# A change to a kernel

A Trainium2 kernel in raw Bass. Each change is traced through the code before it is run; then its result is given, and at the end why.

## The inputs

From the reference program:

~~~python
kernel_name = 'mk_metaformer_d1_conv_nchw512_r4_4e329b'
~~~

The reference program's inputs, by name, type and shape:

~~~text
x: float32 [4, 128, 32, 32]
L0_conv_w_scale1: float32 [32, 128, 1, 1]
L0_conv_gn1_g: float32 [32]
L0_conv_gn1_b: float32 [32]
L0_conv_w_cata: float32 [9, 32, 3, 3]
L0_conv_w_catb: float32 [9, 32, 3, 3]
L0_conv_w_catc: float32 [9, 32, 3, 3]
L0_conv_w_catd: float32 [9, 32, 3, 3]
L0_conv_w_scale2: float32 [32, 160, 1, 1]
L0_conv_gn2_g: float32 [32]
L0_conv_gn2_b: float32 [32]
L0_conv_w_scale3: float32 [128, 32, 1, 1]
L0_conv_gn3_g: float32 [128]
L0_conv_gn3_b: float32 [128]
L0_ffn_gate_w: float32 [8, 128]
L0_ffn_w1: float32 [8, 512, 128]
L0_ffn_b1: float32 [8, 512]
L0_ffn_w2: float32 [8, 128, 512]
L0_ffn_b2: float32 [8, 128]
~~~

## The kernel

This version passes the check below. Parts that the changes do not touch are left out, as marked.

~~~python
from contextlib import ExitStack
import concourse.bass as bass
import numpy as np
from concourse import mybir
from concourse.alu_op_type import AluOpType as ALU
ACT = mybir.ActivationFunctionType
F32 = mybir.dt.float32
F16 = mybir.dt.float16
I32 = mybir.dt.int32
U32 = mybir.dt.uint32
AX_X = mybir.AxisListType.X
P = 128
B, C, HH, WW = 4, 128, 32, 32
HW = HH * WW
T = B * HW
CI = 32
KK = 9
# ... lines 18 to 20 left out
WP = HH + 2 * PAD
HALF = HW // 2
RH = HH // 2
PT = HW // P
# ... lines 25 to 33 stand in the diff
SF = 2.0 ** 12
COLS = {}
def _cols():
# ... lines 37 to 51 stand in the diff
    base = COLS["ident"][0]
    def put(name, value, rows=P):
        a, b = COLS[name]
        c32[:rows, a - base:b - base] = value
    put("ident", np.eye(P))
    put("avg", 1.0 / C)
    put("group", np.kron(np.eye(C // 4), np.full((4, 4), 0.25)))
    fold = np.zeros((2, P // 2, B * KK))
    for pair in range(2):
        for w in range(2):
# ... lines 62 to 80 stand in the diff
    with ctx:
        def sb(name, shape, dt=F32):
            return ctx.enter_context(nc.sbuf_tensor(name, shape, dt))
        def sem(name):
            return ctx.enter_context(nc.semaphore(name))
        X = sb("X", [P, T])
# ... lines 87 to 93 stand in the diff
        WCB = sb("WCB", [P, KK, ND, P // 2], F16)
        W2B = sb("W2B", [P, 5, P])
        W3Z = sb("W3Z", [P, B, P])
        MV = sb("MV", [P, 4, HW])
        MSQ, VAR, LOG = MV[:, 0, :], MV[:, 1, :], MV[:, 2:4, :]
        Z = sb("Z", [P, HW])
        RX = sb("RX", [P, 2 * WP * WP])
        XD = RX[:, 0:WP * WP].rearrange("p (h w) -> p h w", w=WP)
        XP = [RX[:, (2 + i) * WP * WP // 2:(3 + i) * WP * WP // 2].bitcast(F16).rearrange("p (h w) -> p h w", w=WP)
# ... lines 103 to 105 left out
        XTL = RX[:, 0:TT * (C + E)].rearrange("p (t n) -> p t n", t=TT)
        st = sb("st", [P, 2, 6])
        aff = sb("aff", [P, 16])
        FE = sb("FE", [P, 2, PT * B * KK])
# ... lines 110 to 116 stand in the diff
        NROW = C
        XN = SCR[:, TT * C:TT * C + TT * NROW].rearrange("p (t n) -> p t n", n=NROW)
        XSQ = PR[:, 0:T // HW, :].rearrange("p a n -> p (a n)")
        Y2 = Z
        Y3_BANK = (0, 2, 6, 0)
        TOKEN_BANK = (5, 2, 3)
        OHN = 16
        OHR = SCR[:, 0:TT * C].bitcast(F16).rearrange("p (m r n) -> p m r n", r=P, n=OHN)
        OHQ = PR[:, :, :].rearrange("p a n -> p (a n)")[:, 0:3 * TT * NQ].bitcast(F16).rearrange(
            "p (m v q n) -> p m v q n", v=3, q=NQ, n=OHN)
        WIDE = RX[:, TT * (C + E):2 * WP * WP].bitcast(F16)
        IOTA_R = WIDE[:, 0:P * OHN].rearrange("p (r n) -> p r n", n=OHN)
        YIN = SCR[:, 0:2 * TT * C].rearrange("p (j t c) -> p j t c", j=2, c=C)
        CMB = PR[:, 0:2, :].rearrange("p s (i n) -> p s i n", n=C)
        OUT = PR[:, 2:4, :]
        st3 = sb("st3", [P, B, 2, 6])
        mv3 = sb("mv3", [P, 10, B])
        st4 = sb("st4", [P, TT, 6])
        ts = sb("ts", [P, 4, TT])
        gw = sb("gw", [P, 9, TT])
# ... lines 137 to 160 stand in the diff
        def prm_(name):
            a, b = COLS[name]
            return prm[:, a:b]
        def k16_(name):
            a, b = C16[name]
            return k16[:, a:b]
        def bank(i, n=512):
            return PS[:, i, 0:n]
        def banks2(i):
            return PS[:, i:i + 2, :].rearrange("p a n -> p (a n)")
# ... lines 171 to 194 left out
        oh_done, ohp_done, wide_done, gscale_done = sem("oh_done"), sem("ohp_done"), sem("wide_done"), sem("gscale_done")
# ... lines 196 to 201 left out
        tstat_done, tvar_done, tstd_done, taff_done = sem("tstat_done"), sem("tvar_done"), sem("tstd_done"), sem("taff_done")
        xn_done, rows_out = sem("xn_done"), [sem(f"rows_out{b}") for b in range(B)]
        gsub_done, gexp_done = sem("gsub_done"), sem("gexp_done")
        mask_done, rank_done = sem("mask_done"), sem("rank_done")
# ... lines 206 to 218 stand in the diff
        dve_step, pool_step = sem("dve_step"), sem("pool_step")
        out_done = [sem(f"out_done{b}") for b in range(B)]
        pool_held = sem("pool_held")
        PLAN = ('SsDssEsss', 'SsDssEsss', 'SsDssEsss', 'SPsPsDsPE')
# ... lines 223 to 241 left out
                if kind == "P":
                    ACCUMULATE.append((2 * n + 3 + h, d, n, h))
                if n % KK == KK - 1:
                    ACCUMULATE.append((2 * n + h + (14 if d < ND - 1 else 4), d, "S", h))
# ... lines 246 to 260 stand in the diff
            sp.dma_start(prm[:, :], small).then_inc(small_in, 16)
            for b in (1, 3):
                sp.dma_start(X[:, b * HW:(b + 1) * HW], x[b]).then_inc(x_in[b], 16)
            sp.dma_start(WALL[:, 0:E // 2, :], experts[:, 0:E // 2, :]).then_inc(w_in[0], 16)
            for b in range(B):
                sp.wait_ge(xn_done, PT * (b + 1))
                sp.dma_start(xr[b * HW:(b + 1) * HW, :].rearrange("(i p) n -> p i n", p=P),
                             XN[:, b * PT:(b + 1) * PT, :]).then_inc(rows_out[b], 16)
# ... lines 269 to 279 stand in the diff
                    sp.dma_start(out[b][:, h * HALF:(h + 1) * HALF],
                                 OUT[:, b % 2, h * HALF:(h + 1) * HALF]).then_inc(out_done[b], 16)
            for b in range(B):
                sp.wait_ge(out_done[b], 32)
        @block.gpsimd
        def _(pool):
# ... lines 286 to 288 left out
            for d in range(ND):
                for n in range(d * KK, (d + 1) * KK):
                    if PLAN[d][n % KK] == "s":
# ... lines 292 to 294 left out
                        nc.gpsimd.tensor_tensor(SUM2[:, d % 2, :], SUM2[:, d % 2, :], product_buffer(n),
                                                ALU.add).then_inc(ring_used, 1)
            steps = [0]
            def chain(ins):
                steps[0] += 1
                ins.then_inc(pool_step, 1)
                pool.wait_ge(pool_step, steps[0])
            def token_variance(b):
# ... lines 303 to 310 left out
                nc.gpsimd.tensor_scalar(ts[:, 1, s], ts[:, 1, s], 1.0 / C, LN_T_EPS, ALU.mult,
                                        ALU.add).then_inc(tvar_done, 1)
# ... lines 313 to 315 left out
                nc.gpsimd.tensor_tensor(nb[:, s], ts[:, 2, s], rN[:, s], ALU.mult).then_inc(taff_done, 1)
            pool.wait_ge(logit_done, ND)
            nc.gpsimd.tensor_copy(IOTA_R, k16_("iota").unsqueeze(2).to_broadcast([P, P, OHN])).then_inc(wide_done, 1)
            s = slice(HW, 2 * HW)
            pool.wait_ge(r3_done, 2)
            nc.gpsimd.tensor_tensor(X[:, s], X[:, s], R3[:, 1, :], ALU.add).then_inc(x1_done[1], 1)
# ... lines 322 to 324 left out
            nc.gpsimd.tensor_tensor(gw[:, 2, :], gw[:, 2, :], rN, ALU.mult).then_inc(gscale_done, 1)
            pool.wait_ge(gexp_done, 1)
            nc.gpsimd.tensor_scalar(gw[:, 4, :], gw[:, 3, :], 1.0, None, ALU.add).then_inc(gscale_done, 1)
            pool.wait_ge(gates_done, 1)
            nc.gpsimd.tensor_tensor(gates[:, 1, :], gw[:, 3, :], gates[:, 0, :], ALU.mult).then_inc(gates_done, 1)
            for b in range(B):
                pool.wait_ge(rows_out[b], 16)
            def gather(q):
                if q >= NR and q % 2 == 0:
                    pool.wait_ge(xt_done, (q - NR) // 2 + 1)
                    pool.sem_inc(pool_held, 1)
                nc.gpsimd.indirect_dma_start(GX[:, q % NR, :], None, xr, bass.IndirectOffsetOnAxis(
                    ap=dsti[:, 1, q:q + 1].bitcast(U32), axis=0)).then_inc(g_in[q % NR], 16)
            def scatter(q):
                if q % 2 == 0:
# ... lines 340 to 357 stand in the diff
            def inverse_std(out_, var, done):
                steps[0] += 1
                nc.scalar.activation(out_, var, ACT.Ln).then_inc(ln_done, 1)
                act.wait_ge(ln_done, steps[0])
                nc.scalar.activation(out_, out_, ACT.Exp, scale=-0.5).then_inc(done, 1)
            nc.scalar.preload_act_table_set("natural_log_exp_and_others")
            for b in (0, 2):
                act.dma_start(X[:, b * HW:(b + 1) * HW], x[b]).then_inc(x_in[b], 16)
            act.dma_start(k16[:, :], c16).then_inc(c16_in, 16)
            act.dma_start(WALL[:, E // 2:E, :], experts[:, E // 2:E, :]).then_inc(w_in[1], 16)
            for b in range(B):
                act.wait_ge(x_in[b], 16)
                nc.scalar.activation(XSQ[:, b * HW:(b + 1) * HW], X[:, b * HW:(b + 1) * HW],
                                     ACT.Square).then_inc(xsq_done, 1)
            for h in range(2):
                act.wait_ge(mean_done, h + 1)
                nc.scalar.activation(MSQ[:, h * HALF:(h + 1) * HALF], bank(h), ACT.Square).then_inc(mean2_done, 1)
# ... lines 375 to 382 left out
            nc.scalar.activation(XD[(slice(None),) + inner], plane(Z[:, :]), ACT.Relu,
                                 bias=aff[:, 5:6], scale=aff[:, 4:5]).then_inc(xd_done, 1)
            r = HI[1]
            nc.scalar.activation(XP[1][(r,) + inner], plane(Z[r, :]), ACT.Relu,
                                 bias=aff[r, 7:8], scale=aff[r, 6:7]).then_inc(xh_done, 1)
            def evacuate_logits(d):
# ... lines 389 to 391 left out
                for h in range(2):
                    nc.scalar.activation(LOG[:, d % 2, h * HALF:(h + 1) * HALF], PS[:, h, :],
                                         ACT.Copy, scale=1.0 / (SX * SW)).then_inc(log_done, 1)
            def exponential(d):
# ... lines 396 to 398 left out
                nc.scalar.activation(FHL[:, d, :, 0], FE[:, d % 2, :], ACT.Copy).then_inc(fhi_done, 1)
            def evacuate_filters(d):
                act.wait_ge(ft_done, d + 1)
                nc.scalar.activation(FT[0:8 * KK, d, :], PS[0:8 * KK, 5, :].bitcast(F16), ACT.Copy).then_inc(ftc_done, 1)
# ... lines 403 to 409 left out
            nc.scalar.activation(Y2[:, :], banks2(6), ACT.Relu, bias=aff[:, 5:6], scale=aff[:, 4:5]).then_inc(y2_done, 1)
            def relu3(images):
                part = slice(images[0], images[-1] + 1)
# ... lines 413 to 415 left out
                for b in images:
                    nc.scalar.activation(R3[:, b, :], banks2(Y3_BANK[b]), ACT.Relu,
                                         bias=mv3[:, 8, b:b + 1], scale=mv3[:, 7, b:b + 1]).then_inc(r3_done, 1)
            def evacuate_tokens(b, groups=range(PT // 2)):
                for g in (b * PT // 2 + i for i in groups):
                    act.wait_ge(tok_done, g + 1)
                    nc.scalar.activation(XTL[:, 2 * g:2 * g + 2, :].rearrange("p a n -> p (a n)"),
                                         PS[:, TOKEN_BANK[g % 3], 0:2 * (C + E)], ACT.Copy).then_inc(tokc_done, 1)
# ... lines 424 to 426 left out
            def token_norm(b, tiles=range(PT)):
                act.wait_ge(taff_done, b + 1)
                for t in (b * PT + i for i in tiles):
                    nc.scalar.activation(XN[:, t, 0:C], XTL[:, t, 0:C], ACT.Identity, bias=nb[:, t:t + 1],
                                         scale=rN[:, t:t + 1]).then_inc(xn_done, 1)
# ... lines 432 to 437 left out
            for i in range(PT // 2):
# ... lines 439 to 444 left out
            nc.scalar.activation(gw[:, 3, :], gw[:, 2, :], ACT.Exp).then_inc(gexp_done, 1)
            act.wait_ge(gscale_done, 2)
            nc.scalar.activation(gw[:, 4, :], gw[:, 4, :], ACT.Ln).then_inc(gexp_done, 1)
            act.wait_ge(gexp_done, 2)
# ... lines 449 to 477 stand in the diff
                        t = b * PT + h * PT // 2 + i
                        last = nc.scalar.activation(GY[:, (n % 2) * PT // 2 + i, :], YIN[:, 0, t, :], ACT.Copy,
                                                    scale=gates[:, 0, t:t + 1])
                    last.then_inc(gated_done, 1)
        @block.vector
        def _(dve):
            steps = [0]
            def chain(ins):
# ... lines 486 to 491 stand in the diff
            dve.wait_ge(wmean_done, 1)
            nc.vector.tensor_tensor(WC1[:, :], prm_("w1"), bank(7, CI), ALU.subtract).then_inc(wc_ready, 1)
            nc.vector.tensor_tensor(RG[:, P:P + E], prm_("gate"), PS[:, 7, CI:CI + E], ALU.subtract).then_inc(wc_ready, 1)
            chain(nc.vector.tensor_scalar(WCS[:, 0, :], prm_("wcat"), SW, None, ALU.mult))
            chain(nc.vector.scalar_tensor_tensor(WCS[:, 1, :], prm_("wcat"), SW, WCS[:, 0, :], ALU.mult, ALU.subtract))
            dve.wait_ge(zero_done, 6)
            for b in range(B):
# ... lines 499 to 503 left out
                w2 = prm_("w2").rearrange("p (s o) -> p s o", s=5)
                nc.vector.tensor_copy(W2B[rows, 0, b * CI:(b + 1) * CI], w2[rows, 0, :]).then_inc(w2b_ready, 1)
                nc.vector.tensor_scalar(W2B[rows, 1:5, b * CI:(b + 1) * CI], w2[rows, 1:5, :], 1.0 / SF, None,
                                        ALU.mult).then_inc(w2b_ready, 1)
                nc.vector.tensor_copy(W3Z[rows, b, :], prm_("w3")[rows, :]).then_inc(w3z_ready, 1)
            for h in range(2):
# ... lines 510 to 512 left out
                nc.vector.scalar_tensor_tensor(VAR[:, s], bank(4 + h), LN_C_EPS, MSQ[:, s], ALU.add,
                                               ALU.subtract).then_inc(var_done, 1)
# ... lines 515 to 522 left out
            nc.vector.tensor_scalar(aff[:, 1:2], aff[:, 1:2], GN_EPS, None, ALU.add).then_inc(gvar_done, 1)
# ... lines 524 to 527 left out
            nc.vector.tensor_scalar(aff[:, 6:8], aff[:, 4:6], SX, None, ALU.mult).then_inc(gaff_done, 1)
# ... lines 529 to 531 left out
            for i in range(2):
# ... lines 533 to 535 left out
                nc.vector.scalar_tensor_tensor(XP[i][(LO[i],) + inner], XD[r], SX, XP[i][r], ALU.mult,
                                               ALU.subtract).then_inc(xl_done, 1)
            def softmax(d, step):
# ... lines 539 to 541 left out
                if step == 0:
                    dve.wait_ge(tlog_done, d + 1)
                    nc.vector.tensor_reduce(m, tl, AX_X, ALU.max).then_inc(fmax_done, 1)
                if step == 1:
                    dve.wait_ge(fmax_done, d + 1)
                    nc.vector.tensor_tensor(fe, tl, wide, ALU.subtract).then_inc(fsub_done, 1)
                if step == 2:
                    dve.wait_ge(fexp_done, d + 1)
                    nc.vector.tensor_reduce(m, fe, AX_X, ALU.add).then_inc(fsum_done, 1)
# ... lines 551 to 553 left out
                if step == 4:
                    dve.wait_ge(frec_done, d + 1)
                    nc.vector.scalar_tensor_tensor(fe, fe, SF, wide, ALU.mult, ALU.mult).then_inc(fn_done, 1)
                if step == 5:
                    dve.wait_ge(fhi_done, d + 1)
                    nc.vector.tensor_tensor(FHL[:, d, :, 1], FE[:, d % 2, :], FHL[:, d, :, 0], ALU.subtract).then_inc(fhl_done, 1)
            for step in range(6):
                softmax(0, step)
            for n in range(NPR):
# ... lines 563 to 573 left out
                for h in range(2):
# ... lines 575 to 577 left out
                    nc.vector.tensor_tensor(plane(buffer[:, h * HALF:(h + 1) * HALF]),
                                            tap_view(XD, DILS[d], k, h * RH, RH),
                                            plane(bank(FB_BANK[(2 * n + h) % 3])), ALU.mult).then_inc(prod_done, 1)
                if kind == "E":
                    dve.wait_ge(prod_done, 2 * n + 2)
                    nc.vector.tensor_tensor(SUM1[:, d % 2, :], SUM1[:, d % 2, :], OWN, ALU.add).then_inc(own_used, 1)
# ... lines 584 to 587 left out
            nc.vector.tensor_scalar(aff[:, 1:2], aff[:, 1:2], GN_EPS, None, ALU.add).then_inc(gn2v_done, 1)
# ... lines 589 to 591 left out
            nc.vector.tensor_tensor(aff[:, 5:6], gn[:, 3:4], aff[:, 5:6], ALU.subtract).then_inc(gn2a_done, 1)
            def channel_stats(b):
                dve.wait_ge(y3_done, b + 1)
                for h in range(2):
                    last = nc.vector.bn_stats(st3[:, b, h, :], bank(Y3_BANK[b] + h))
                chain(last)
                chain(nc.vector.bn_aggr(mv3[:, 0:2, b], st3[:, b, :, :].rearrange("p a b -> p (a b)")))
            def channel_squares(a, b):
                m = mv3[:, :, a:b]
                chain(nc.vector.tensor_tensor(m[:, 2, :], m[:, 0, :], m[:, 0, :], ALU.mult))
                nc.vector.tensor_tensor(m[:, 1, :], m[:, 1, :], m[:, 2, :], ALU.add).then_inc(gs_done, b - a)
            def group_norm3(a, b):
# ... lines 604 to 607 left out
                nc.vector.scalar_tensor_tensor(m[:, 4, :], m[:, 3, :], GN_EPS, m[:, 4, :], ALU.add,
                                               ALU.subtract).then_inc(gn3v_done, b - a)
# ... lines 610 to 612 left out
                nc.vector.tensor_scalar(m[:, 8, :], m[:, 8, :], -1.0, gn[:, 5:6], ALU.mult,
                                        ALU.add).then_inc(gn3a_done, b - a)
            def residual(b):
                s = slice(b * HW, (b + 1) * HW)
                dve.wait_ge(r3_done, b + 1)
                nc.vector.tensor_tensor(X[:, s], X[:, s], R3[:, b, :], ALU.add).then_inc(x1_done[b], 1)
            def token_stats(b):
                for i in range(PT):
                    if i % 2 == 0:
                        dve.wait_ge(tokc_done, (b * PT + i) // 2 + 1)
                    last = nc.vector.bn_stats(st4[:, b * PT + i, :], XTL[:, b * PT + i, 0:C])
                last.then_inc(tstat_done, 1)
# ... lines 625 to 640 left out
            zeros, sl = g8[:, 5, :], g8[:, 0, :]
            before = flat8[:, 6 * E * TT:7 * E * TT + 1]
            def choose(a, b):
# ... lines 644 to 647 left out
                def largest(L, top, first, onehot):
# ... lines 649 to 651 left out
                    chain(nc.vector.tensor_reduce(first[:, a:b], code[:, a:b, :], AX_X, ALU.min))
                    chain(nc.vector.tensor_tensor(onehot[:, a:b, :], code[:, a:b, :], wide(first), ALU.is_equal))
                dve.wait_ge(tokc_done, b // 2)
                raw = XTL[:, a:b, C:C + E]
                largest(raw, gw[:, 1, :], gw[:, 6, :], oh1)
                chain(nc.vector.scalar_tensor_tensor(L[:, a:b, :], oh1[:, a:b, :], -1e30, raw, ALU.mult, ALU.add))
# ... lines 658 to 660 left out
            choose(0, 2 * PT)
            token_stats(2)
            choose(2 * PT, TT)
            et = "p (e t) -> p t e"
            nc.vector.tensor_tensor(mask16[:, :].rearrange(et, e=E), oh1, oh2, ALU.add).then_inc(mask_done, 1)
            nc.vector.tensor_tensor(gw[:, 2, :], gw[:, 5, :], gw[:, 1, :], ALU.subtract).then_inc(gsub_done, 1)
            token_stats(3)
            dve.wait_ge(rank_done, 1)
            dve.wait_ge(zeros_done, 2)
# ... lines 670 to 684 stand in the diff
            chain(nc.vector.tensor_copy(si[:, 0, :], slot[:, :]))
            chain(nc.vector.tensor_scalar(si[:, 1, :], si[:, 0, :], 7, None, ALU.arith_shift_right))
            nc.vector.tensor_scalar(si[:, 2, :], si[:, 0, :], P - 1, None, ALU.bitwise_and).then_inc(si_done, 1)
            nc.vector.tensor_copy(q16[:, :], si[:, 1, :]).then_inc(qr_done, 1)
# ... lines 689 to 692 left out
            for m in range(2 * TT // OHN):
                s = slice(m * OHN, (m + 1) * OHN)
                def over(v, k):
                    return v.unsqueeze(1).to_broadcast([P, k, OHN])
                nc.vector.tensor_tensor(OHQ[:, m, 2, :, :], IOTA_R[:, 0:NQ, :], over(q16[:, s], NQ),
                                        ALU.is_equal).then_inc(oh_done, 1)
                nc.vector.tensor_tensor(OHR[:, m, :, :], IOTA_R, over(r16[:, s], P), ALU.is_equal).then_inc(ohr_done, 1)
# ... lines 700 to 751 stand in the diff
                            last = nc.vector.scalar_tensor_tensor(CMB[:, b % 2, h * PT // 2 + i, :], YIN[:, 1, t, :],
                                                                  gates[:, 1, t:t + 1], GY[:, h * PT // 2 + i, :],
                                                                  ALU.mult, ALU.add)
                        last.then_inc(comb_done, 1)
                if b >= 1:
# ... lines 757 to 759 left out
                    for h in range(2):
                        dve.wait_ge(ot_done, 2 * c + h + 1)
                        nc.vector.tensor_tensor(OUT[:, c % 2, h * HALF:(h + 1) * HALF], bank(2 * (c % 2) + h),
                                                X[:, c * HW + h * HALF:c * HW + (h + 1) * HALF], ALU.add).then_inc(fin_done, 1)
        @block.tensor
        def _(pe):
            pe.wait_ge(small_in, 16)
            nc.tensor.matmul(bank(7, CI + E), prm_("avg"), prm[:, COLS["w1"][0]:COLS["gate"][1]],
                             start=True, stop=True).then_inc(wmean_done, 1)
            def per_image(first_bank, lhs, rhs, done, wait=None):
                for h in range(2):
                    for b in range(B):
                        if wait:
                            wait(b)
                        last = nc.tensor.matmul(PS[b * CI:(b + 1) * CI, first_bank + h, :], lhs,
                                                rhs[:, b * HW + h * HALF:b * HW + (h + 1) * HALF], start=True, stop=True)
                    last.then_inc(done, 1)
            per_image(0, prm_("avg")[:, 0:CI], X, mean_done, lambda b: pe.wait_ge(x_in[b], 16))
            per_image(4, prm_("avg")[:, 0:CI], XSQ, msq_done, lambda b: pe.wait_ge(xsq_done, b + 1))
# ... lines 779 to 782 left out
                    nc.tensor.matmul(bank(b), k16_("ident"), k16_("sel")[:, 0:HALF], start=True, stop=True)
            def logits(d, tap):
                if tap == 0 and d >= 1:
                    pe.wait_ge(log_done, 2 * d)
                for h in range(2):
                    for i, t in enumerate(XP):
                        if d == 0 and tap == 0 and h == 0:
                            pe.wait_ge(xl_done, i + 1)
                        last = nc.tensor.matmul(PS[i * (P // 2):(i + 1) * (P // 2), h, :], WCB[:, tap, d, :],
                                                tap_view(t, DILS[d], tap, h * RH, RH), start=(tap == 0), stop=(tap == KK - 1))
                if tap == KK - 1:
                    last.then_inc(logit_done, 1)
            def turn_logits(d, i):
# ... lines 796 to 799 left out
                last = nc.tensor.matmul(PS[:, 5, i * B * KK:(i + 1) * B * KK], LOG[:, d % 2, i * P:(i + 1) * P],
                                        prm_("fold"), start=True, stop=True)
                if i == PT - 1:
                    last.then_inc(tlog_done, 1)
            def turn_filters(d):
                pe.wait_ge(fhl_done, d + 1)
                w = 2 * B * KK
                for i in range(PT):
                    last = nc.tensor.transpose(PS[0:w, 5, i * (P // 2):(i + 1) * (P // 2)].bitcast(F16),
                                               FHL[:, d, :, :].rearrange("p a b -> p (a b)")[:, i * w:(i + 1) * w],
                                               k16_("ident"))
                last.then_inc(ft_done, 1)
            def spread(g):
# ... lines 813 to 818 left out
                nc.tensor.matmul(bank(FB_BANK[g % 3]), k16_("sel")[0:8 * KK, k * P:(k + 1) * P],
                                 FT[0:8 * KK, d, h * HALF:(h + 1) * HALF], start=True, stop=True).then_inc(fb_done, 1)
# ... lines 821 to 839 left out
            for h in range(2):
                last = nc.tensor.matmul(bank(6 + h), W2B[:, 0, :], tap_view(XD, 1, KK // 2, h * RH, RH),
                                        start=True, stop=False)
            last.then_inc(acc_done, 1)
# ... lines 844 to 849 left out
            for g in range(ACCUMULATE[-1][0] + 1):
# ... lines 851 to 855 left out
                d, at = divmod(g, 2 * KK)
# ... lines 857 to 864 left out
            def third_conv(b):
# ... lines 866 to 871 left out
                for h in range(2):
                    last = nc.tensor.matmul(bank(Y3_BANK[b] + h), W3Z[:, b, :], Y2[:, h * HALF:(h + 1) * HALF],
                                            start=True, stop=True)
                last.then_inc(y3_done, 1)
# ... lines 876 to 879 left out
            def tokens(b):
                pe.wait_ge(x1_done[b], 1)
                for g in range(b * PT // 2, (b + 1) * PT // 2):
# ... lines 883 to 886 left out
                    for i in range(2):
                        t = 2 * g + i
                        last = nc.tensor.matmul(PS[:, TOKEN_BANK[g % 3], i * (C + E):(i + 1) * (C + E)],
                                                X[:, t * P:(t + 1) * P], RG[:, :], start=True, stop=True)
                    last.then_inc(tok_done, 1)
# ... lines 892 to 902 left out
            nc.tensor.matmul(bank(0, E * TT), k16_("before"), mask16[:, :], start=True, stop=True)
            nc.tensor.matmul(bank(1, E * TT), k16_("ones"), mask16[:, :], start=True, stop=True).then_inc(rank_done, 1)
            for n in range(2 * TT):
                m = n // OHN
                if n % OHN == 0:
                    for ready in (ohp_done, ohr_done, ohq_done):
                        pe.wait_ge(ready, m + 1)
                last = nc.tensor.matmul(bank(4, 2 * NQ), OHR[:, m, :, n % OHN], OHQ[:, m, 0:2, :, n % OHN],
# ... lines 911 to 948 stand in the diff
                for h in range(2):
                    pe.wait_ge(comb_done, 2 * b + h + 1)
                    for i in range(PT // 2):
                        last = nc.tensor.transpose(PS[:, 2 * (b % 2) + h, i * P:(i + 1) * P],
                                                   CMB[:, b % 2, h * PT // 2 + i, :], prm_("ident"))
                    last.then_inc(ot_done, 1)
def kernel(**inputs):
    import concourse.bacc as _bacc
    from concourse.bass_utils import run_bass_kernel_spmd as _run
    a = {k.replace("L0_", ""): np.asarray(v) for k, v in inputs.items()}
    rep = lambda v: np.tile(v, (B, 1))
    col = lambda v, n: np.tile(v.reshape(-1, 1), (n, 1))
    wcat = np.stack([a[f"conv_w_cat{s}"].reshape(KK, CI, KK).transpose(1, 2, 0) for s in "abcd"], 2)
    c32, c16 = shape_constants()
    small = np.concatenate([
        col(a["conv_gn1_g"], B), col(a["conv_gn1_b"], B), col(a["conv_gn2_g"], B), col(a["conv_gn2_b"], B),
        col(a["conv_gn3_g"], 1), col(a["conv_gn3_b"], 1),
        a["conv_w_scale1"].reshape(CI, C).T, a["ffn_gate_w"].T,
        rep(wcat.reshape(CI, -1)),
        rep(a["conv_w_scale2"].reshape(CI, 5, CI).transpose(2, 1, 0).reshape(CI, -1)),
        rep(a["conv_w_scale3"].reshape(C, CI).T),
        c32], 1)
    arrays = {
        "x": a["x"].reshape(B, C, HW), "small": small, "c16": c16,
        "experts": np.concatenate([
# ... lines 974 to 980 stand in the diff
    aps = {k: nc.dram_tensor(k, v.shape, mybir.dt.from_np(v.dtype), kind="ExternalInput").ap() for k, v in arrays.items()}
    out = nc.dram_tensor("out", [B, C, HW], F32, kind="ExternalOutput").ap()
    build(nc, out=out, **aps)
    r = _run(nc, [arrays], core_ids=[0])
    return r.results[0]["out"].reshape(B, C, HH, WW)
~~~

## The check

Each version is built for the chip and then run in the instruction-level simulator with its race detector on. The run must end, and the outputs must be finite and agree with the reference within bounds. A version can fail by a data race, a semaphore race, a deadlock, NaN or inf, wrong values, a read of memory that it has not written, or a refusal by the build. The simulator fills memory that was never written with NaN and refuses most reads of bytes that still belong to an earlier tile.

## Change 1, to the kernel above

~~~diff
--- before.py
+++ after.py
@@ -25,9 +25,9 @@
 TT = T // P
 E, HID = 8, 512
 HC = HID // P
-PAIR = 2 * P
-NJ = (2 * T + E * (PAIR - 1)) // PAIR
-NQ = 2 * NJ
+NQ = 2 * TT
+STEP = 2 * P
+NJ = (2 * T + E * (STEP - 1)) // STEP
 LN_C_EPS, GN_EPS, LN_T_EPS = 1e-6, 1e-5, 1e-5
 SX = 2.0 ** 7
 SW = 2.0 ** 8
@@ -37,15 +37,15 @@
     at = 0
     for name, n in (("gn", 6), ("w1", CI), ("gate", E), ("wcat", KK * ND * KK), ("w2", 5 * CI),
                     ("w3", C), ("ident", P), ("avg", P), ("group", P), ("fold", 4 * KK), ("iota8", E),
-                    ("iotaq", NQ), ("row1", 1)):
+                    ("count", NJ), ("row", 1)):
         COLS[name] = (at, at + n)
         at += n
     return at
 NS = _cols()
-WX = {"w1": (0, HID), "w2": (HID, 2 * HID), "b1": (2 * HID, 2 * HID + HC), "b2": (2 * HID + HC, 2 * HID + HC + C)}
+WX = {"w1": (0, HID), "w2": (HID, 2 * HID), "b1": (2 * HID, 2 * HID + HC), "b2": (2 * HID + HC, 2 * HID + HC + 1)}
 NWX = WX["b2"][1]
 C16 = {"ident": (0, P), "before": (P, 2 * P), "ones": (2 * P, 3 * P), "iota": (3 * P, 4 * P),
-       "iotaq": (4 * P, 4 * P + NQ), "sel": (4 * P + NQ, 4 * P + NQ + KK * P)}
+       "sel": (4 * P, 4 * P + KK * P)}
 NC16 = C16["sel"][1]
 def shape_constants():
     c32 = np.zeros((P, NS - COLS["ident"][0]), np.float32)
@@ -62,19 +62,18 @@
             fold[pair, 2 * KK * w:2 * KK * (w + 1), 2 * KK * pair:2 * KK * (pair + 1)] = np.eye(2 * KK)
     put("fold", fold.reshape(P, B * KK))
     put("iota8", np.arange(E))
-    put("iotaq", np.arange(NQ))
-    put("row1", np.arange(1, P + 1)[:, None])
+    put("count", np.arange(1, NJ + 1))
+    put("row", np.arange(P)[:, None])
     c16 = np.zeros((P, NC16), np.float16)
     c16[:, 0:P] = np.eye(P)
     c16[:, P:2 * P] = np.triu(np.ones((P, P)), 1)
     c16[:, 2 * P:3 * P] = 1.0
     c16[:, 3 * P:4 * P] = np.arange(P)
-    c16[:, 4 * P:4 * P + NQ] = np.arange(NQ)
     sel = np.zeros((B, KK, 2, KK, B, CI), np.float16)
     for b in range(B):
         for k in range(KK):
             sel[b, k, :, k, b, :] = 1.0
-    c16[:B * KK * 2, 4 * P + NQ:] = sel.reshape(B * KK * 2, KK * P)
+    c16[:B * KK * 2, 4 * P:] = sel.reshape(B * KK * 2, KK * P)
     return c32, c16
 def build(nc, x, small, c16, experts, out):
     ctx = ExitStack()
@@ -87,7 +86,7 @@
         prm = sb("prm", [P, NS])
         k16 = sb("k16", [P, NC16], F16)
         WALL = sb("WALL", [P, E, NWX])
-        SCR = sb("SCR", [P, 2 * TT * C + NWX])
+        SCR = sb("SCR", [P, 2 * TT * C + STEP])
         RG = sb("RG", [P, P + E])
         WC1 = sb("WC1", [P, CI])
         WCS = sb("WCS", [P, 2, KK * ND * KK], F16)
@@ -110,7 +109,8 @@
         mx = sb("mx", [P, ND, PT * B])
         FHL = sb("FHL", [P, ND, PT * B * KK, 2], F16)
         FT = sb("FT", [P, ND, HW], F16)
-        PR = sb("PR", [P, 8, HW])
+        PRF = sb("PRF", [P, 8 * HW + STEP])
+        PR = PRF[:, 0:8 * HW].rearrange("p (a n) -> p a n", a=8)
         DIRECT = MV[:, 0:2, :]
         SUM1, SUM2, RING, OWN = PR[:, 0:2, :], PR[:, 2:4, :], PR[:, 4:7, :], PR[:, 7, :]
         R3 = PR[:, 0:4, :]
@@ -137,24 +137,26 @@
         rN, nb = gw[:, 0, :], ts[:, 3, :]
         g8 = FT[:, :, :].rearrange("p d n -> p (d n)").bitcast(F32).rearrange("p (k n) -> p k n", k=8)
         mask16 = sb("mask16", [P, E * TT], F16)
-        e8 = sb("e8", [P, 3, E])
+        e8 = sb("e8", [P, 4, E])
         e8i = sb("e8i", [P, 2, E], I32)
         si = sb("si", [P, 3, 2 * TT], I32)
         slot = sb("slot", [P, 2 * TT])
         q16, r16 = sb("q16", [P, 2 * TT], F16), sb("r16", [P, 2 * TT], F16)
-        ge = FHL[:, :, :, :].rearrange("p d g v -> p (d g v)").bitcast(F32)[:, 0:NQ * E]
-        eid = sb("eid", [P, NQ])
-        eidi = sb("eidi", [P, NQ], I32)
-        dst = sb("dst", [P, 2, NQ])
+        ge = FHL[:, :, :, :].rearrange("p d g v -> p (d g v)").bitcast(F32)[:, 0:2 * NJ * E].rearrange(
+            "p (v n) -> p v n", v=2)
+        at = sb("at", [P, 4, NJ])
+        ati = sb("ati", [P, 2, NJ], I32)
+        dst = sb("dst", [P, NQ])
         dsti = sb("dsti", [P, 3, NQ], I32)
         gates = sb("gates", [P, 2, TT])
         NR = 8
-        WE = SCR[:, TT * C:TT * C + 4 * NWX].rearrange("p (s n) -> p s n", s=4)
-        GX = PR[:, 6:8, :].rearrange("p s n -> p (s n)")[:, 0:NR * NROW].rearrange("p (r n) -> p r n", r=NR)
-        XT = MV[:, 1, :].rearrange("p (s n) -> p s n", s=4)
+        NWE = 3
+        GX = RX[:, 0:NR * C].rearrange("p (r n) -> p r n", r=NR)
+        YS = RX[:, NR * C:2 * NR * C].rearrange("p (r n) -> p r n", r=NR)
+        WE = RX[:, 2 * NR * C:2 * NR * C + NWE * NWX].rearrange("p (s n) -> p s n", s=NWE)
+        XTA, YTA = SCR, PRF
         GF = MV[:, 2:4, :]
         GY = MV[:, 0, :].rearrange("p (s n) -> p s n", n=C)
-        YS = PR[:, 5, :].rearrange("p (r n) -> p r n", r=NR)
         PS = ctx.enter_context(nc.psum_tensor("PS", [P, 8, 512], F32))
         xr = nc.dram_tensor("token_rows", [T, NROW], F32).ap()
         yr = nc.dram_tensor("expert_rows", [2 * T, C], F32).ap()
@@ -206,13 +208,13 @@
         scatter_ready = sem("scatter_ready")
         zeros_done, si_done = sem("zeros_done"), sem("si_done")
         qr_done, ohr_done, ohq_done = sem("qr_done"), sem("ohr_done"), sem("ohq_done")
-        dest_done, eid_done = sem("dest_done"), sem("eid_done")
+        dest_done, steps_done, pad_done = sem("dest_done"), sem("steps_done"), sem("pad_done")
         we_ready = sem("we_ready")
         gather_ready = sem("gather_ready")
         g_in = [sem(f"g_in{j}") for j in range(8)]
         y_out = [sem(f"y_out{j}") for j in range(8)]
         xt_done, xtc_done, h_done, gelu_done = sem("xt_done"), sem("xtc_done"), sem("h_done"), sem("gelu_done")
-        y_done, ys_done = sem("y_done"), sem("ys_done")
+        y_done, yt_done, to_done, ys_done = sem("y_done"), sem("yt_done"), sem("to_done"), sem("ys_done")
         y_in = [sem(f"y_in{i}") for i in range(2 * B)]
         comb_done, ot_done, fin_done = sem("comb_done"), sem("ot_done"), sem("fin_done")
         gates_done, gated_done = sem("gates_done"), sem("gated_done")
@@ -246,15 +248,32 @@
         ACCUMULATE.sort(key=lambda a: a[0])
         def accumulated(d, what):
             return 2 + [a[1:] for a in ACCUMULATE].index((d, what, 1))
-        TLEAD, OLAG = 2, 1
-        WLEAD = 2
-        SLAG = 8
+        NPAIR = NQ // 2
+        OLAG, WLEAD = 1, 2
+        SPILL = E - 1
+        TURN_OUT_LAG = SPILL + 2
+        AHEAD = 30
+        def turned_by(j):
+            if j < 0:
+                return 2
+            lead = 2 + min(3, j // 3) if j < 12 else max(2, 5 - (j - 8) // 4)
+            return max(turned_by(j - 1), min(NPAIR, j + 1 + lead))
         def part(j, name):
             a, b = WX[name]
-            return WE[:, j % 4, a:b]
-        def hidden_out(j, c):
-            at = (c % 2) * PAIR
-            return PS[:, 2 + 2 * (j % 2) + c // 2, at:at + PAIR]
+            return WE[:, j % NWE, a:b]
+        def first_layer(j, c):
+            at = (c % 2) * STEP
+            return PS[:, 2 + 2 * (j % 2) + c // 2, at:at + STEP]
+        def halves(b, k):
+            return PS[:, b, (k % 2) * STEP:(k % 2 + 1) * STEP]
+        def column(engine, j):
+            return nc.values_load(ati[0:1, 1, j:j + 1], engines=(engine,), min_val=0, max_val=2 * T - 1,
+                                  skip_runtime_bounds_check_because="a step begins at a slot of its expert")
+        def load_outputs(engine, b, h):
+            t0 = b * PT + h * PT // 2
+            engine.dma_start(YIN[:, :, t0:t0 + PT // 2, :].rearrange("p c t n -> p c (t n)"),
+                             yr.rearrange("(p c t) n -> p c (t n)", c=2, t=TT)[:, :, t0 * C:(t0 + PT // 2) * C]
+                             ).then_inc(y_in[2 * b + h], 16)
         block = ctx.enter_context(nc.Block())
         @block.sync
         def _(sp):
@@ -269,11 +288,7 @@
             for j in range(NR):
                 sp.wait_ge(y_out[j], 16 * ((NQ - 1 - j) // NR + 1))
             for b in range(B):
-                for h in range(2):
-                    t0 = b * PT + h * PT // 2
-                    for c in range(2):
-                        sp.dma_start(YIN[:, c, t0:t0 + PT // 2, :], yr[c * T + t0 * P:c * T + t0 * P + HALF, :].rearrange(
-                            "(i p) n -> p i n", p=P)).then_inc(y_in[2 * b + h], 16)
+                load_outputs(sp, b, 0)
             for b in range(B):
                 for h in range(2):
                     sp.wait_ge(fin_done, 2 * b + h + 1)
@@ -340,18 +355,17 @@
                     pool.wait_ge(ys_done, q // 2 + 1)
                     pool.sem_inc(pool_held, 1)
                 nc.gpsimd.indirect_dma_start(yr, bass.IndirectOffsetOnAxis(ap=dsti[:, 2, q:q + 1].bitcast(U32), axis=0),
-                                             YS[:, q % NR, :], None, bounds_check=2 * T - 1,
-                                             oob_is_err=False).then_inc(y_out[q % NR], 16)
+                                             YS[:, q % NR, :], None).then_inc(y_out[q % NR], 16)
             pool.wait_ge(gather_ready, 1)
             pool.sem_inc(pool_held, 1)
-            for q in range(NQ + SLAG):
+            for q in range(NQ + AHEAD):
                 if q < NQ:
                     gather(q)
-                if q == SLAG:
+                if q == AHEAD:
                     pool.wait_ge(scatter_ready, 1)
                     pool.sem_inc(pool_held, 1)
-                if q >= SLAG:
-                    scatter(q - SLAG)
+                if q >= AHEAD:
+                    scatter(q - AHEAD)
         @block.scalar
         def _(act):
             steps = [0]
@@ -449,29 +463,32 @@
             nc.scalar.activation(gates[:, 0, :], gw[:, 4, :], ACT.Exp, scale=-1.0).then_inc(gates_done, 1)
             for m in range(2 * TT // OHN):
                 act.wait_ge(oh_done, m + 1)
-                nc.scalar.activation(OHQ[:, m, 1, :, :], OHQ[:, m, 2, :, :], ACT.Copy, scale=prm_("row1")).then_inc(ohp_done, 1)
+                nc.scalar.activation(OHQ[:, m, 1, :, :], OHQ[:, m, 2, :, :], ACT.Copy, scale=prm_("row")).then_inc(ohp_done, 1)
             nc.scalar.preload_act_table_set("gelu_and_others")
-            def turned(j):
-                act.wait_ge(xt_done, j + 1)
-                nc.scalar.activation(XT[:, j % 4, :], PS[:, j % 2, 0:PAIR], ACT.Copy).then_inc(xtc_done, 1)
+            def turned(k):
+                act.wait_ge(xt_done, k + 1)
+                nc.scalar.activation(XTA[:, k * STEP:(k + 1) * STEP], PS[:, k % 2, 0:STEP], ACT.Copy).then_inc(xtc_done, 1)
             def gelu(j):
                 act.wait_ge(h_done, j + 1)
                 for c in range(HC):
-                    last = nc.scalar.activation(GF[:, j % 2, c * PAIR:(c + 1) * PAIR], hidden_out(j, c),
+                    last = nc.scalar.activation(GF[:, j % 2, c * STEP:(c + 1) * STEP], first_layer(j, c),
                                                 ACT.Gelu, bias=part(j, "b1")[:, c:c + 1])
                 last.then_inc(gelu_done, 1)
-            for j in range(TLEAD):
-                turned(j)
+            for k in range(turned_by(-1)):
+                turned(k)
             for j in range(NJ):
                 gelu(j)
-                if j + TLEAD < NJ:
-                    turned(j + TLEAD)
+                for k in range(turned_by(j - 1), turned_by(j)):
+                    turned(k)
             act.wait_ge(gates_done, 2)
-            act.wait_ge(y_done, NJ)
+            for j in range(NR):
+                act.wait_ge(y_out[j], 16 * ((NQ - 1 - j) // NR + 1))
+            for b in range(B):
+                load_outputs(act, b, 1)
             for b in range(B):
                 for h in range(2):
                     n = 2 * b + h
-                    act.wait_ge(y_in[n], 32)
+                    act.wait_ge(y_in[n], 16)
                     if n >= 2:
                         act.wait_ge(comb_done, n - 1)
                     for i in range(PT // 2):
@@ -486,6 +503,7 @@
                 steps[0] += 1
                 ins.then_inc(dve_step, 1)
                 dve.wait_ge(dve_step, steps[0])
+            nc.vector.memset(XTA[:, 2 * T:2 * T + STEP], 0.0).then_inc(pad_done, 1)
             dve.wait_ge(small_in, 16)
             a, g = COLS["w1"][0], COLS["gate"][0]
             nc.vector.tensor_copy(RG[:, 0:P], prm_("ident"))
@@ -670,15 +688,7 @@
             chain(nc.vector.tensor_tensor_scan(before[:, 1:], bank(1, E * TT), zeros, 0.0, ALU.add, ALU.max))
             by_e = lambda v: v.rearrange("p (e t) -> p e t", e=E)
             begin, ends = by_e(before[:, :-1])[:, :, 0], by_e(before[:, 1:])[:, :, TT - 1]
-            ntl, tend, off = (e8[:, k, :] for k in range(3))
-            chain(nc.vector.scalar_tensor_tensor(e8i[:, 0, :], ends, float(PAIR - 1), begin, ALU.add, ALU.subtract))
-            chain(nc.vector.tensor_scalar(e8i[:, 1, :], e8i[:, 0, :], 8, None, ALU.arith_shift_right))
-            chain(nc.vector.tensor_scalar(ntl, e8i[:, 1, :], 2.0, None, ALU.mult))
-            chain(nc.vector.tensor_tensor_scan(tend, ntl, ntl, 0.0, ALU.add, ALU.max))
-            chain(nc.vector.tensor_tensor(off, tend, ntl, ALU.subtract))
-            chain(nc.vector.scalar_tensor_tensor(off, off, float(P), begin, ALU.mult, ALU.subtract))
             chain(nc.vector.tensor_tensor(sl, before[:, :-1], bank(0, E * TT), ALU.add))
-            chain(nc.vector.tensor_tensor(by_e(sl), by_e(sl), off.unsqueeze(2).to_broadcast([P, E, TT]), ALU.add))
             for c, oh in enumerate((oh1, oh2)):
                 chain(nc.vector.tensor_tensor(code, oh, sl.rearrange(et, e=E), ALU.mult))
                 chain(nc.vector.tensor_reduce(slot[:, c * TT:(c + 1) * TT], code, AX_X, ALU.add))
@@ -700,52 +710,68 @@
                 dve.wait_ge(oh_done, m + 1)
                 nc.vector.tensor_tensor(OHQ[:, m, 0, :, :], OHQ[:, m, 2, :, :], over(k16_("iota")[:, s], NQ),
                                         ALU.mult).then_inc(ohq_done, 1)
-            gq = ge[:, :].rearrange("p (q e) -> p q e", e=E)
-            chain(nc.vector.tensor_tensor(gq, prm_("iotaq").unsqueeze(2).to_broadcast([P, NQ, E]),
-                                          tend.unsqueeze(1).to_broadcast([P, NQ, E]), ALU.is_ge))
-            chain(nc.vector.tensor_reduce(eid[:, :], gq, AX_X, ALU.add))
-            nc.vector.tensor_scalar(eidi[:, :], eid[:, :], float(E - 1), None, ALU.min).then_inc(eid_done, 1)
+            size, nst, tend, short = (e8[:, k, :] for k in range(4))
+            chain(nc.vector.tensor_tensor(size, ends, begin, ALU.subtract))
+            chain(nc.vector.tensor_scalar(e8i[:, 0, :], size, float(STEP - 1), None, ALU.add))
+            chain(nc.vector.tensor_scalar(e8i[:, 1, :], e8i[:, 0, :], 8, None, ALU.arith_shift_right))
+            chain(nc.vector.tensor_copy(nst, e8i[:, 1, :]))
+            chain(nc.vector.tensor_tensor_scan(tend, nst, nst, 0.0, ALU.add, ALU.max))
+            chain(nc.vector.scalar_tensor_tensor(short, nst, -float(STEP), size, ALU.mult, ALU.add))
+            step = at[:, 0, :]
+            chain(nc.vector.tensor_scalar(step, prm_("count"), tend[:, E - 1:E], -1.0, ALU.min, ALU.add))
+            past, gone = (ge[:, v, :].rearrange("p (q e) -> p q e", e=E) for v in range(2))
+            chain(nc.vector.tensor_tensor(past, step.unsqueeze(2).to_broadcast([P, NJ, E]),
+                                          tend.unsqueeze(1).to_broadcast([P, NJ, E]), ALU.is_ge))
+            chain(nc.vector.tensor_tensor(gone, past, short.unsqueeze(1).to_broadcast([P, NJ, E]), ALU.mult))
+            chain(nc.vector.tensor_reduce(at[:, 1, :], past, AX_X, ALU.add))
+            chain(nc.vector.tensor_reduce(at[:, 2, :], gone, AX_X, ALU.add))
+            nc.vector.tensor_scalar(ati[:, 0, :], at[:, 1, :], float(E - 1), None, ALU.min).then_inc(steps_done, 1)
+            nc.vector.scalar_tensor_tensor(ati[:, 1, :], step, float(STEP), at[:, 2, :], ALU.mult, ALU.add).then_inc(steps_done, 1)
             dve.wait_ge(dest_done, 1)
-            chain(nc.vector.tensor_copy(dst[:, 0, :], PS[:, 4, NQ:2 * NQ]))
-            chain(nc.vector.scalar_tensor_tensor(dst[:, 1, :], bank(4, NQ), float(P), dst[:, 0, :], ALU.mult, ALU.add))
-            chain(nc.vector.tensor_scalar(dsti[:, 0, :], dst[:, 1, :], -1.0, 0.0, ALU.add, ALU.max))
+            chain(nc.vector.tensor_copy(dst[:, :], PS[:, 4, NQ:2 * NQ]))
+            chain(nc.vector.scalar_tensor_tensor(dsti[:, 0, :], bank(4, NQ), float(P), dst[:, :], ALU.mult, ALU.add))
             nc.vector.tensor_scalar(dsti[:, 1, :], dsti[:, 0, :], T - 1, None, ALU.bitwise_and).then_inc(gather_ready, 1)
-            chain(nc.vector.tensor_scalar(dst[:, 0, :], dst[:, 1, :], 1.0, 4.0 * T, ALU.is_lt, ALU.mult))
-            nc.vector.scalar_tensor_tensor(dsti[:, 2, :], dst[:, 1, :], -1.0, dst[:, 0, :], ALU.add,
+            nc.vector.scalar_tensor_tensor(dsti[:, 2, :], dst[:, :], float(2 * TT), bank(4, NQ), ALU.mult,
                                            ALU.add).then_inc(scatter_ready, 1)
             def finish(j):
                 dve.wait_ge(y_done, j + 1)
-                s = 2 * j % NR
-                if 2 * j >= NR:
+                s = column(mybir.EngineType.DVE, j)
+                nc.vector.tensor_scalar(YTA[:, bass.ds(s, STEP)], halves(6, j), part(j, "b2"), None,
+                                        ALU.add).then_inc(yt_done, 1)
+            def turned_out(k):
+                s = 2 * k % NR
+                dve.wait_ge(to_done, k + 1)
+                if 2 * k >= NR:
                     for r in (s, s + 1):
-                        dve.wait_ge(y_out[r], 16 * (2 * j // NR))
-                nc.vector.tensor_tensor(YS[:, s:s + 2, :], PS[:, 6 + j % 2, 0:2 * C].rearrange("p (i n) -> p i n", i=2),
-                                        part(j, "b2").unsqueeze(1).to_broadcast([P, 2, C]), ALU.add).then_inc(ys_done, 1)
+                        dve.wait_ge(y_out[r], 16 * (2 * k // NR))
+                nc.vector.tensor_copy(YS[:, s:s + 2, :].rearrange("p r n -> p (r n)"), halves(7, k)).then_inc(ys_done, 1)
             def take_expert(j):
-                if j >= 4:
-                    dve.wait_ge(ys_done, j - 3)
-                e = nc.values_load(eidi[0:1, 2 * j:2 * j + 1], engines=(mybir.EngineType.DVE,), min_val=0, max_val=E - 1,
+                e = nc.values_load(ati[0:1, 0, j:j + 1], engines=(mybir.EngineType.DVE,), min_val=0, max_val=E - 1,
                                    skip_runtime_bounds_check_because="a minimum with E - 1 bounds it")
-                nc.vector.tensor_copy(WE[:, j % 4, :], WALL[:, bass.ds(e, 1), :].rearrange("p e n -> p (e n)")).then_inc(we_ready, 1)
+                nc.vector.tensor_copy(WE[:, j % NWE, :], WALL[:, bass.ds(e, 1), :].rearrange("p e n -> p (e n)")).then_inc(we_ready, 1)
             for w in range(2):
                 dve.wait_ge(w_in[w], 16)
-            dve.wait_ge(eid_done, 1)
+            dve.wait_ge(steps_done, 2)
             for b in range(B):
                 dve.wait_ge(rows_out[b], 16)
             for j in range(WLEAD):
                 take_expert(j)
             for j in range(NJ + OLAG):
+                if j >= OLAG:
+                    finish(j - OLAG)
+                if 0 <= j - TURN_OUT_LAG < NPAIR:
+                    turned_out(j - TURN_OUT_LAG)
                 if j + WLEAD < NJ:
                     take_expert(j + WLEAD)
-                if j >= OLAG:
-                    finish(j - OLAG)
+            for k in range(NJ + OLAG - TURN_OUT_LAG, NPAIR):
+                turned_out(k)
             dve.wait_ge(gates_done, 2)
             for b in range(B + 1):
                 if b < B:
                     if b >= 2:
                         dve.wait_ge(ot_done, 2 * (b - 1))
                     for h in range(2):
-                        dve.wait_ge(y_in[2 * b + h], 32)
+                        dve.wait_ge(y_in[2 * b + h], 16)
                         dve.wait_ge(gated_done, 2 * b + h + 1)
                         for i in range(PT // 2):
                             t = b * PT + h * PT // 2 + i
@@ -911,38 +937,54 @@
                                         start=(n == 0), stop=(n == 2 * TT - 1))
             last.then_inc(dest_done, 1)
             keep_busy(16, 7)
-            def turn(j):
+            def turn_in(k):
+                if k >= 2:
+                    pe.wait_ge(xtc_done, k - 1)
                 for i in range(2):
-                    q = 2 * j + i
+                    q = 2 * k + i
                     pe.wait_ge(g_in[q % NR], 16 * (q // NR + 1))
-                    last = nc.tensor.transpose(PS[:, j % 2, i * P:(i + 1) * P], GX[:, q % NR, :], prm_("ident"))
+                    last = nc.tensor.transpose(PS[:, k % 2, i * P:(i + 1) * P], GX[:, q % NR, :], prm_("ident"))
                 last.then_inc(xt_done, 1)
             def hidden(j):
                 pe.wait_ge(we_ready, j + 1)
-                pe.wait_ge(xtc_done, j + 1)
+                pe.wait_ge(xtc_done, min(j + 1, NPAIR))
+                s = column(mybir.EngineType.PE, j)
                 for c in range(HC):
-                    last = nc.tensor.matmul(hidden_out(j, c), part(j, "w1")[:, c * P:(c + 1) * P],
-                                            XT[:, j % 4, :], start=True, stop=True)
+                    last = nc.tensor.matmul(first_layer(j, c), part(j, "w1")[:, c * P:(c + 1) * P],
+                                            XTA[:, bass.ds(s, STEP)], start=True, stop=True)
                 last.then_inc(h_done, 1)
             def output(j):
                 pe.wait_ge(gelu_done, j + 1)
                 if j >= 2:
-                    pe.wait_ge(ys_done, j - 1)
+                    pe.wait_ge(yt_done, j - 1)
+                for c in range(HC):
+                    last = nc.tensor.matmul(halves(6, j), part(j, "w2")[:, c * C:(c + 1) * C],
+                                            GF[:, j % 2, c * STEP:(c + 1) * STEP], start=(c == 0), stop=(c == HC - 1))
+                last.then_inc(y_done, 1)
+            def turn_out(k):
+                pe.wait_ge(yt_done, min(k + SPILL + 1, NJ))
+                if k >= 2:
+                    pe.wait_ge(ys_done, k - 1)
                 for i in range(2):
-                    for c in range(HC):
-                        a = c * PAIR + i * P
-                        last = nc.tensor.matmul(PS[:, 6 + j % 2, i * C:(i + 1) * C], GF[:, j % 2, a:a + P],
-                                                part(j, "w2")[:, c * C:(c + 1) * C], start=(c == 0), stop=(c == HC - 1))
-                last.then_inc(y_done, 1)
-            for j in range(TLEAD):
-                turn(j)
+                    q = 2 * k + i
+                    last = nc.tensor.transpose(halves(7, k)[:, i * P:(i + 1) * P], YTA[:, q * P:(q + 1) * P], prm_("ident"))
+                last.then_inc(to_done, 1)
+            pe.wait_ge(pad_done, 1)
+            pe.wait_ge(steps_done, 2)
+            for k in range(turned_by(-1)):
+                turn_in(k)
             for j in range(NJ + OLAG):
                 if j < NJ:
                     hidden(j)
-                if j + TLEAD < NJ:
-                    turn(j + TLEAD)
                 if j >= OLAG:
                     output(j - OLAG)
+                if 0 <= j - TURN_OUT_LAG < NPAIR:
+                    turn_out(j - TURN_OUT_LAG)
+                if j < NJ:
+                    for k in range(turned_by(j - 1), turned_by(j)):
+                        turn_in(k)
+            for k in range(NJ + OLAG - TURN_OUT_LAG, NPAIR):
+                turn_out(k)
             for b in range(B):
                 if b >= 2:
                     pe.wait_ge(fin_done, 2 * (b - 1))
@@ -974,7 +1016,7 @@
             a["ffn_w1"].transpose(2, 0, 1),
             a["ffn_w2"].reshape(E, C, HC, P).transpose(3, 0, 2, 1).reshape(P, E, HID),
             a["ffn_b1"].reshape(E, HC, P).transpose(2, 0, 1),
-            np.tile(a["ffn_b2"].reshape(1, E, C), (P, 1, 1))], 2),
+            a["ffn_b2"].T.reshape(C, E, 1)], 2),
     }
     arrays = {k: np.ascontiguousarray(v) for k, v in arrays.items()}
     nc = _bacc.Bacc("TRN2", target_bir_lowering=False, num_devices=1)
~~~

### Trace

1. Hunks in order.
- Constants: TT=32, NQ=64, STEP=256, NJ=(8192+2040)//256=39.
- COLS: `count` and `row` replace `iotaq` and `row1`; `b2` becomes one column, so NWX=1029.
- SCR 8448 floats; PRF 8448 floats with PR as a view.
- GX, YS, WE (3 slots) move into RX; XTA=SCR, YTA=PRF; new `at`, `ati`.
- New semaphores `steps_done`, `pad_done`, `yt_done`, `to_done`.
- Helpers `turned_by`, `halves`, `column`, `load_outputs`; NPAIR=32, TURN_OUT_LAG=9, AHEAD=30.
- SP and ACT share the YIN loads, one DMA each, `y_in` wait 16.
- Pool: scatter without bounds check.
- ACT: `turned` writes XTA; the `y_done` wait is replaced by `y_out` waits.
- DVE: pad memset, unpadded slots, step table, `finish` (bank 6), `turned_out` (bank 7), `take_expert` loses its `ys_done` wait.
- PE: `turn_in`, dynamic `hidden`, `output` to bank 6, `turn_out` to bank 7.
- Host: `b2` transposed.

2. Space. WE ends at 2048+3·1029=5135 floats. RX already holds XTL (32·136=4352) plus IOTA_R (1024 floats), so it has at least 5376. WALL shrinks by 8·127 floats and SCR by 900; PRF grows by 256. Nothing here overflows.

3. Indices. Slots run 0..8191 and all are filled, since each token picks two experts. `q16`=slot>>7 lies in 0..63, which matches NQ. `dsti[0]`=128n+p with n=c·32+t; `& 4095` gives token 128t+p. `dsti[2]`=64p+n ≤ 8191 agrees with `"(p c t) n"`, so the scatter stays in bounds and writes every row of `yr`. Each `y_in[n]` now gets one DMA of 16, matching both waits.

4. Step table. `short`=size−256·nst lies in −255..0. The column is 256·step plus the `short` of past experts, so s_j ≤ 256j. `hidden(j)` reads below 256(j+1), which `xtc_done ≥ min(j+1, 32)` covers. Reads beyond 8192 land in the memset pad, and `pe.wait_ge(pad_done, 1)` orders them. Whether the omitted lines use that part of SCR cannot be seen.
For YTA, s_j ≥ 256j−7·255, so pair k is touched only by steps j ≤ k+7, and `yt_done ≥ min(k+8, 39)` covers these. Clamped repeat steps start at 7936 or above, that is in pair 31, which waits for 39.

5. Aliases. Can a new writer overtake an old reader?
- GX over XTL: the gathers follow `rows_out[b]` (after ACT's `token_norm`) and `gather_ready` (after DVE's chained reads).
- WE over XTL and IOTA_R: DVE waits for `rows_out` and `dest_done`; the latter follows `ohr_done`.
- XTA over OHR and XN: `xt_done` comes after the one-hot matmuls and after gathers that waited for `rows_out`.
- YIN over XTA, CMB over YTA: all `y_out` waits follow `ys_done` 32, hence `to_done` 32, hence `yt_done` 39 and `hidden(38)`.
Each has a chain of waits.

6. Deadlock. `scatter(0)` at q=30 needs `ys_done` 1, so `turn_out(0)` at PE trip 9. Before it PE turns `turned_by(8)`=13 pairs, gathers 0..25, all issued earlier. In general `turned_by(j)` ≤ j+6, so `turn_out(k)` has at most k+14 pairs before it, and gathers up to 30+2k precede `scatter(2k)`.
In the other direction, `turn_out(k)` waits for `turned_out(k−2)`, which needs the scatters of pair k−6. Those sit behind gathers needing `xt_done` k+6. PE has turned `turned_by(k+8)` ≥ min(32, k+11) by then. The last waits, `to_done` 32 and `y_out` 128, are reachable. No cycle forms.

7. Banks 0..5. `turn_in(k)` writes bank k%2 after `xtc_done ≥ k−1`, which is ACT's read of pair k−2. `hidden(j)` reuses the banks of `gelu(j−2)`; `output(j−2)` waited for `gelu_done ≥ j−1` and precedes it, and the Trainium skill (PSUM — Partial Sum Buffer) states that matmuls start and complete in program order. Bank 4's last DVE read, the `scatter_ready` instruction, is queued ahead of the copy that raises `we_ready` to 2, which `hidden(1)` waits for; this rests on DVE queue order alone and is a small doubt.

8. Bank 6. `halves(6, j)` is `PS[:, 6, (j % 2) * STEP:(j % 2 + 1) * STEP]`, so both parities share one bank on all 128 partitions. Before the change they were banks 6 and 7.
- `output(0)` writes columns 0:256 and raises `y_done` to 1.
- `finish(0)` waits `y_done ≥ 1` and reads columns 0:256 on DVE.
- `output(1)` writes columns 256:512. Its only wait is `gelu_done ≥ 2`, because `if j >= 2` guards the `yt_done` wait.

Does any other wait order `finish(0)` against `output(1)`? PE runs `hidden(2)` just before, with `we_ready ≥ 3`. That count comes from `take_expert(2)` on DVE trip 0, before `finish(0)`. The next copy, `take_expert(3)`, gates `hidden(3)`, which comes after `output(1)`. `gelu_done` 2 and `xtc_done` come from ACT and do not depend on `finish`.
Middle trip: `output(20)` waits `yt_done ≥ 19`, that is `finish(18)`; `turn_out(11)` earlier on that side waits `yt_done ≥ 19` at most; `finish(19)` reads the other half unordered. Last trip: `output(38)` against `finish(37)`, the same gap.
The Trainium skill (PSUM — Partial Sum Buffer) states that a TensorE write and a VectorE read on one bank and quadrant collide even at disjoint columns, and that guarding must go by bank. This pair is unordered on every trip from j=1.

9. Bank 7. `turn_out(k)` waits `ys_done ≥ k−1`, which is `turned_out(k−2)`. `turned_out(k−1)` reads the other half with nothing ordering it: the same conflict, first at k=1 on PE trip 10, later than step 8.

10. Same-engine pairs on DVE. On trip 1, `finish(0)` reads `part(0, "b2")` in slot 0 and the next instruction, `take_expert(3)`, overwrites slot 0; the removed `ys_done` wait used to separate such a pair. PE and ACT readers of that slot are closed by `y_done ≥ 1`. Also `finish(j)` and `finish(j+1)` write overlapping YTA columns at an expert boundary, with no wait that orders them. For write-after-read and write-after-write on one engine the Trainium skill does not say. If flagged, both are data races too.

11. Operands. `halves` gives 256 fp32 columns; lhsT `w2` is 128×128, which yields channels on partitions, matching the `[P,1]` bias. The four-matmul group in a half completes before the next `start` clears the bank's bits. DVE takes at most one PSUM input in each new instruction. How the builder treats register-offset operands on PE is not visible.

12. Weighing. Indices, coverage, aliases and progress hold. First and present on every schedule is the missing order in bank 6, `output(1)` against `finish(0)`. The bank 7 conflict follows it, and the DVE slot overwrite at trip 1 is a possible report of the same kind. The forecast is a data race.

Verdict before the run: it fails with a data race (chance of passing: 17 in 100).

### Result

The version failed with a data race.

~~~text
PsumBankConflict: PSUM bank conflict (core 0): DVE READ(PS) and the earlier PE WRITE(PS) both use PSUM bank 6, partitions 0-31, and nothing orders them: the earlier instruction is PE instruction #545 and engine DVE is only synchronized with PE instructions through #535.
Prior Instruction I-3508 :  PE Matmult out=[dt.float32@PS_set+3328:[[4096, 128], [1, 256]]] in=[dt.float32@MV_set+3840:[[4096, 128], [1, 256]], dt.float32@RX_set+3973:[[6272, 128], [1, 128]]] start_tensor_calc=False stop_tensor_calc=True tile_size=(128, 128) tile_position=(0, 0)  update:S[y_done]++1
Current Instruction I-1852 : DVE TensorScalarPtr out=[dt.float32@PRF_set:R[DVE_tmp_1850][[8448, 128], [1, 256]]] in=[dt.float32@PS_set+3072:[[4096, 128], [1, 256]], dt.float32@RX_set+3076:[[6272, 128], [1, 1]]] op0=AluOpType.add reverse0=False op1=AluOpType.bypass reverse1=False apply_transpose=False is_tensor_scalar_addr=False is_scalar_tensor_tensor=False is_tensor_tensor_scan=False negate_second_output=False  update:S[yt_done]++1
~~~

## Trying a fix

Step 8 found this fault: the PE matmul into PS+3328 is the last one of `output(1)`, the DVE read at PS+3072 is `finish(0)`, both in bank 6. `output(j)` must wait for `finish(j-1)`. Steps 9 and 10 name the bank 7 twin and the `WE` slot, closed likewise.

~~~diff
--- before.py
+++ after.py
@@ -747,4 +747,6 @@
                 nc.vector.tensor_copy(YS[:, s:s + 2, :].rearrange("p r n -> p (r n)"), halves(7, k)).then_inc(ys_done, 1)
             def take_expert(j):
+                if j >= NWE:
+                    dve.wait_ge(yt_done, j - NWE + 1)
                 e = nc.values_load(ati[0:1, 0, j:j + 1], engines=(mybir.EngineType.DVE,), min_val=0, max_val=E - 1,
                                    skip_runtime_bounds_check_because="a minimum with E - 1 bounds it")
@@ -956,6 +958,6 @@
             def output(j):
                 pe.wait_ge(gelu_done, j + 1)
-                if j >= 2:
-                    pe.wait_ge(yt_done, j - 1)
+                if j >= 1:
+                    pe.wait_ge(yt_done, j)
                 for c in range(HC):
                     last = nc.tensor.matmul(halves(6, j), part(j, "w2")[:, c * C:(c + 1) * C],
@@ -964,6 +966,6 @@
             def turn_out(k):
                 pe.wait_ge(yt_done, min(k + SPILL + 1, NJ))
-                if k >= 2:
-                    pe.wait_ge(ys_done, k - 1)
+                if k >= 1:
+                    pe.wait_ge(ys_done, k)
                 for i in range(2):
                     q = 2 * k + i
~~~

Each half of banks 6 and 7 is now read before PE writes the other half, and `finish(j)` follows `finish(j-1)` through `y_done`. The new risk is a cycle: `turn_out(k)` needs `turned_out(k-1)`, hence scatters of pair k-5, hence `xt_done` k+7, while PE has turned min(32, k+11) pairs. The self-wait counts a `finish` issued just before. Progress holds; a later fault behind the first, such as one at the register offsets, remains possible. Chance of passing: 77 in 100.

The patched version passed the check.

The run confirms that the patched version ends with matching values and no reported race; it was not run on a chip. The patch cures the fault but gives up the overlap of `output(j)` with `finish(j-1)`, and of the turns in bank 7. No hunk was tested alone, so the need for the `WE` wait is not proven. The text before the patch states `output(1)` and `finish(0)` as fact; the offsets in the message fit `output(7)` and `finish(6)` too, and the missing order is the same for both pairs.

## Why change 1 failed

The Trainium skill (PSUM — Partial Sum Buffer) gives the deciding rule: two engines on one bank and quadrant need ordering, even at disjoint columns. Before the change `PS[:, 6 + j % 2, 0:2 * C]` gave each parity its own bank, so the two-back wait covered that bank's last reader. A chip would be harmed when the accesses overlap: that page reports status 1004 and mostly wrong read data.

The trace in hindsight. Step 8 decided it, naming bank 6, the missing order and the likely pair.

The first result settles step 11's doubt: the register-offset operands built. Step 7's bank 4 doubt drew no report in the patched version's full run, which settles nothing about the chip. The failing run left the pairs of steps 9 and 10 open. The patched version orders them all, the overlapping `YTA` writes through `y_done`, so whether any would fail by itself was not run.

Step 3's filled slots rest on left-out lines of `choose`, and step 4's pad on unseen uses of SCR; the patched version's pass is consistent with both. Step 2 only bounded RX at 5376 floats; the message shows 6272.

To carry over. When a change folds two alternating PSUM buffers into halves of one bank, check that each TensorE write is ordered, by its own wait or by a chain of others, after the reader of the immediately preceding trip; a two-back wait alone suffices only when the parities lie in different banks or quadrants.
